# A change to a kernel

A Trainium2 kernel in raw Bass. Each change is traced through the code before it is run; then its result is given, and at the end why.

## The inputs

From the reference program:

~~~python
kernel_name = 'mk_seq_postln_d1_jaxref_r8_45a0e1'
~~~

The reference program's inputs, by name, type and shape:

~~~text
L0_attn_x: float32 [2, 1024, 128]
L0_attn_w_qkv: float32 [128, 384]
L0_attn_q_scale: float32 [8]
L0_attn_k_scale: float32 [8]
L0_attn_w_proj: float32 [128, 128]
L0_attn_b_proj: float32 [128]
L0_ffn_w1_w: float32 [512, 128]
L0_ffn_w1_s: float32 [512]
L0_ffn_w2_w: float32 [512, 128]
L0_ffn_w2_s: float32 [512]
L0_ffn_h1_w: float32 [512, 512]
L0_ffn_h1_s: float32 [512]
L0_ffn_h2_w: float32 [512, 512]
L0_ffn_h2_s: float32 [512]
L0_ffn_w3_w: float32 [128, 512]
L0_ffn_w3_s: float32 [128]
~~~

## The kernel

This version passes the check below. Parts that the changes do not touch are left out, as marked.

~~~python
from contextlib import ExitStack
import numpy as np
import concourse.bass as bass
from concourse import mybir
F32 = mybir.dt.float32
F32R = mybir.dt.float32r
BF16 = mybir.dt.bfloat16
I32 = mybir.dt.int32
ALU = mybir.AluOpType
ACT = mybir.ActivationFunctionType
AX = mybir.AxisListType
P = 128
BATCH, SEQ, DIM = 2, 1024, 128
HEADS, HD = 16, 8
TOK = BATCH * SEQ
HID = 512
CH = 512
NCH = TOK // CH
TILES = CH // P
HG = 4
NG = HEADS // HG
KT = SEQ // P
STEPS = NG * KT
BLOCKS = CH // 32
PARTS = 2
QROWS = PARTS * PARTS * HD
MPARTS = 3
HM = HID // P
VW = HD + 1
EPS_RMS, EPS_LN = 1e-6, 1e-5
LOGIT_BOUND = 60.0
MIX_FIRST = 19
MIX_CHUNK = 20
CHAIN_CHUNK = 29
C_S1, C_S2, C_H1, C_H2, C_W3 = 0, 4, 8, 12, 16
C_Q, C_QS, C_K, C_KS = 17, 18, 19, 20
C_QLOW, C_KLOW = 21, 22
NCOL = 23
C_S2H = NCOL
STORED = 16 * PARTS
LOADED = 16 * 3
ROWS_ONLY = 16 * 2
SHIFTED = 16 * HG
WARM = 8
KEEP_WARM = (5, 6, 2, 10, 2, 3)
WARM_STEPS = {28: 7}
ZERO_ROWS = 2
UP_SLOTS = (14, 16, 18, 20, 22, 24, 27, 28)
GATE_STEPS = (8, 10, 12, 15)
GATE_SLOTS = (21, 26, 32, 32)
HIDDEN_SLOTS = ((33, 36, 40, 42), (44, 48, 51, 52))
GELU_STEPS = (20, 26)
GELU_TILES = (((0,), (1,), (2,), (3,)), ((0, 1), (2, 3)))
ACTS = HM + len(GELU_TILES[0]) + len(GELU_TILES[1])
HELD_STEPS = (2, 14, 18, 19, 20, 22, 25, 29)
SPLIT_SLOTS = ((42, 42, 42, 43), (52, 52, 54, 55))
X_SLOT, DOWN_SLOT, Y_SLOT = 12, 56, 59
PROJ_SLOT = 5
Q, K, QS, KS, V = range(5)
W_AT = {K: 0, KS: P, Q: 2 * P, QS: 3 * P, V: 4 * P}
DIRECT = {0: 2, 2: 3, 4: 4, 8: 6, 12: 7}
LATE = ((1, Q), (2, K), (2, Q), (3, K), (3, Q))
TASKS = (("v", 1), ("proj", 0), ("swap", 0), ("var", 0),
# ... lines 64 to 67 left out
TASK_SLOTS = (5, 10, 18, 22, 23, 26, 30, 31, 34, 38, 40, 42, 46, 48, 50, 54, 56, 59, 62)
V_PAIR = 7
SQUARE_PAIRS = (11, 23, 31, 43, 51)
RINV_PAIRS = (22, 30, 38, 49, 57)
def tiles_in_turn(swaps):
    order, found = [0, 1, 2], []
    for u in range(2 * STEPS):
        if u in swaps:
            order[0], order[1] = order[1], order[0]
        found.append(order.pop(0))
        order.append(found[-1])
    assert found[-3:] == [0, 1, 2]
    return found
TILE_SWAPS = (43, 54)
TILE_OF = tiles_in_turn(TILE_SWAPS)
def gelu_count(layer, i):
    return HM + sum(len(GELU_TILES[n]) for n in range(layer)) + i + 1
def wait(eng, sem, count):
    if isinstance(count, int) and count <= 0:
        return
    eng.wait_ge(sem, count)
def build(nc, x_t, x_n, w_qkv, cols, scale_rows, bias, w_proj, w1, w2, h1, h2, w3, tables, means, eye, out):
    ctx = ExitStack()
    with ctx:
        def sb(name, shape, dt):
            return ctx.enter_context(nc.sbuf_tensor(name, shape, dt))
        def sem(name):
            return ctx.enter_context(nc.semaphore(name))
        q_scr = nc.dram_tensor("q_scr", [HEADS * QROWS, TOK], F32).ap()
        k_scr = nc.dram_tensor("k_scr", [HEADS * QROWS, TOK], F32).ap()
        m_scr = nc.dram_tensor("m_scr", [MPARTS, HEADS, TOK], BF16).ap()
# ... lines 99 to 101 left out
        col = sb("col", [P, NCOL + HM], F32)
# ... lines 103 to 106 left out
        x1, yo = (rope[:, i * CH:(i + 1) * CH].rearrange("p (t c) -> p t c", t=TILES) for i in (2, 3))
# ... lines 108 to 134 left out
        NW = 2 * HID + 2 * HM * HID + HM * P
        W1, W2, H1, H2, W3 = 0, HID, 2 * HID, 2 * HID + HM * HID, 2 * HID + 2 * HM * HID
        STAGE = HM * HID
# ... lines 138 to 140 left out
        act_o = ffn[:, 2 * HM * CH:3 * HM * CH]
        w_hi = sb("w_hi", [P, NW], F32R)
        w_lo = sb("w_lo", [P, NW], F32R)
        x_hi = sb("x_hi", [P, CH], F32R)
        x_lo = sb("x_lo", [P, CH], F32R)
        g_hi = sb("g_hi", [P, HM, CH], F32R)
        g_lo = sb("g_lo", [P, HM, CH], F32R)
# ... lines 148 to 154 left out
        MT = HG * TILES
# ... lines 156 to 160 left out
        ps = ctx.enter_context(nc.psum_tensor("ps", [P, 8, CH], F32))
        O_BANK, MIX_BANK = 6, 7
# ... lines 163 to 218 left out
        last_given = sem("last_given")
# ... lines 220 to 223 left out
        last_up = sem("last_up")
        last_read = sem("last_read")
        last_high = sem("last_high")
        last_high_act = sem("last_high_from_scalar")
        last_x_high = sem("last_x_high")
        last_hidden = sem("last_hidden")
        last_act = sem("last_act")
        last_split = sem("last_split")
# ... lines 232 to 239 left out
        max_chain = sem("max_chain")
        block = ctx.enter_context(nc.Block())
        R_PROJ, R_X, R_DOWN, R_Y = 0, 2, 4, 5
        G_ATTN, G_X, G_SPLIT, G_Y = 0, 2, 4, 6
        HT = TILES // 2
        HC = CH // 2
        def parts_of(t, at):
            return parts[:, t % 2].rearrange("p a (i q) -> p i a q", i=2)[:, at]
        def strips(scr, g):
            return scr.rearrange("(j r) t -> j r t", j=HG)[:, bass.ds(HD * PARTS * PARTS * g, HD * PARTS * PARTS)]
        def s_tile(u):
            return ps[:, 2 * TILE_OF[u]:2 * TILE_OF[u] + 2, :]
        @block.sync
        def _(sp):
            def load_x(t):
                sp.dma_start(xT[:, t * CH:(t + 1) * CH], x_t[:, t * CH:(t + 1) * CH]).then_inc(in_x[t], 16)
            def load_tables(n, t0, t1):
                sp.dma_start(rope_t[:, :, t0:t1], tables.rearrange("p (a t) -> p a t", a=2)[:, :, t0:t1]).then_inc(in_rope[n], 16)
            sp.dma_start(wq[:, 0:2 * P], w_qkv[:, 0:2 * P]).then_inc(in_wk, 16)
            load_tables(0, 0, HC)
            sp.dma_start(wq[:, 2 * P:4 * P], w_qkv[:, 2 * P:4 * P]).then_inc(in_wq, 16)
            load_tables(1, HC, CH)
            load_x(1)
            sp.dma_start(wq[:, 4 * P:5 * P], w_qkv[:, 4 * P:5 * P]).then_inc(in_wv, 16)
            load_tables(2, CH, SEQ)
# ... lines 265 to 270 left out
            def stored_rows(k_tiles, q_tiles):
                for t in k_tiles:
                    sp.wait_ge(k_out[t], STORED)
                for t in q_tiles:
                    sp.wait_ge(q_out[t], STORED)
            def load_rows(dst, scr, g, t0, count, signal):
                sp.dma_start(dst.bitcast(F32), strips(scr, g)[:, :, bass.ds(t0, count)]).then_inc(signal, 16)
            def load_group(c, g, shifted=False, values=True, free=True):
                slot = g % 2
                if free:
# ... lines 281 to 291 left out
            def maxima(n, c, g):
                sp.wait_ge(max_split, n + 1)
                load_rows(ka[:, 0], k_scr, g, c // 2 * SEQ, SEQ, max_in)
                load_rows(qa[:, 0], q_scr, g, c * CH, CH, max_in)
                sp.wait_ge(max_rows, n + 1)
                for i in range(MPARTS):
                    sp.dma_start(m_scr[i, bass.ds(HG * g, HG), bass.ds(c * CH, CH)],
                                 max_row[i * MT:(i + 1) * MT, :]).then_inc(max_stored, 16)
# ... lines 300 to 342 left out
        def _(pool):
            pool.dma_start(col[:, 0:NCOL], cols).then_inc(in_cols, 16)
            pool.dma_start(srow[:], scale_rows).then_inc(in_scales, 16)
            pool.memset(v_all[:], 1.0).then_inc(v_ones, 1)
            pool.memset(ones_k[:], 1.0).then_inc(ones_set, 1)
            pool.memset(mhalf[:], -0.5).then_inc(half_set, 1)
            pool.wait_ge(half_set, 1)
            def stage(dst, src, blocks, signal):
                pool.dma_start(dst.rearrange("p (k o) -> p k o", k=blocks), src.rearrange("(k p) o -> p k o", p=P)).then_inc(signal, 16)
            def store(n, t, at):
                rows = (k_scr, q_scr)[at][:, t * CH:(t + 1) * CH].rearrange("(r b a) t -> r b a t", b=PARTS, a=PARTS)
                for i in range(PARTS):
                    pool.wait_ge(parts_done, PARTS * n + i + 1)
                    pool.dma_start((rows[:, i, :, :], rows[:, :, i, :])[at],
                                 parts_of(t, at)[:, i:i + 1, :].bitcast(F32).to_broadcast([P, PARTS, CH])).then_inc((k_out, q_out)[at][t], 16)
            pool.wait_ge(qk_proj, 4)
            stage(h1_raw, h1, HM, in_h1)
            store(0, 0, 0)
            store(1, 0, 1)
            store(2, 1, 0)
            stage(h2_raw, h2, HM, in_h2)
            pool.wait_ge(h1_taken, 1)
            stage(w_raw[:, W1:W1 + HID], w1, 1, in_w123)
            stage(w_raw[:, W2:W2 + HID], w2, 1, in_w123)
            stage(w_raw[:, 2 * HID:2 * HID + HM * P], w3, HM, in_w123)
            store(3, 1, 1)
            store(4, 2, 0)
            store(5, 2, 1)
            store(6, 3, 0)
            store(7, 3, 1)
            def rsqrt(n):
                pool.wait_ge(var1, n + 1)
                pool.tensor_tensor(rs[:], ve[:], mhalf[:], ALU.pow).then_inc(rstd, 1)
            def finish(c):
                rsqrt(2 * c)
                rsqrt(2 * c + 1)
                pool.wait_ge(y_ready, c + 1)
                pool.dma_start(out.rearrange("(t p) c -> p t c", p=P)[:, bass.ds(c * TILES, TILES), :], yo).then_inc(stored, 16)
                pool.wait_ge(stored, 16 * (c + 1))
                pool.nop().then_inc(yo_free, 1)
            pool.nop().then_inc(yo_free, 1)
            with pool.Fori(0, NCH - 1) as c:
                finish(c)
            for n in range(4):
                tiles = slice((n % 2) * HT, (n % 2 + 1) * HT)
                pool.wait_ge(last_var, n + 1)
                pool.tensor_tensor(rs[:, tiles], ve[:, tiles], mhalf[:, tiles], ALU.pow).then_inc(last_rstd, 1)
        @block.tensor
        def _(pe):
            def proj(i, bank, t):
                return pe.matmul(bank, wq[:, W_AT[i]:W_AT[i] + P], xT[:, t * CH:(t + 1) * CH], start=True, stop=True)
            def proj_half(i, bank, hf):
                return pe.matmul(bank, wq[:, W_AT[i]:W_AT[i] + P], xT[:, hf * HC:(hf + 1) * HC], start=True, stop=True)
            def project_v(bank, t):
                for i in range(TILES):
                    mm = pe.matmul(bank[:, i * P:(i + 1) * P], xT[:, t * CH + i * P:t * CH + (i + 1) * P], wq[:, W_AT[V]:W_AT[V] + P],
                                   start=True, stop=True)
                return mm
            def variance(bank, squares):
                return pe.matmul(bank, mean8[:], squares, start=True, stop=True)
# ... lines 403 to 427 left out
            def values(c, step):
                g, kt = divmod(step, KT)
                pe.wait_ge(exp_done, 64 * c + 2 * step + 2)
                if kt == 0:
                    wait(pe, o_copied, 4 * c + g)
                for h in range(HG):
                    v = v_all[:, 0, g, kt, h, :] if isinstance(c, int) and c == 0 and g < 2 else va[:, g % 2, kt, h, :]
                    mm = pe.matmul(ps[32 * h:32 * h + VW, O_BANK, :], v, probs[:, step % 4, h, :],
                                   start=(kt == 0), stop=(kt == KT - 1))
                mm.then_inc(pv_done, 1)
            use = [0]
            def mix(base):
                n = use[0]
                use[0] += 1
                wait(pe, mix_free, base + n)
                return ps[:, MIX_BANK, :]
            def project(base, c):
                bank = mix(base)
                pe.wait_ge(attn_turned, c + 1)
                for i in range(TILES):
                    mm = pe.matmul(bank[:, i * P:(i + 1) * P], attnT[:, i * P:(i + 1) * P], wp[:], start=True, stop=True)
                mm.then_inc(mix_ready, 1)
            def x_transpose(base, c):
                bank = mix(base)
                pe.wait_ge(x1_ready, c + 1)
                for i in range(TILES):
                    mm = pe.transpose(bank[:, i * P:(i + 1) * P], x1[:, i, :], ident[:])
                mm.then_inc(mix_ready, 1)
            def w_at(col0):
                return w_hi[:, col0:col0 + P], w_lo[:, col0:col0 + P]
            def up(base, c, i, passes):
                m, w = i // 2, (W1, W2)[i % 2]
                bank = mix(base)
                pe.wait_ge(xs_ready, c + 1)
                todo = [(a, x) for a in w_at(w + m * P)[:1 + (passes > 2)] for x in (x_hi[:], x_lo[:])]
                for j, (a, x) in enumerate(todo):
                    mm = pe.matmul(bank, a, x, start=(j == 0), stop=(j == len(todo) - 1))
                mm.then_inc(mix_ready, 1)
            def from_tiles(bank, c, layer, w_of, first, passes):
                for k in range(HM):
                    if first:
                        pe.wait_ge(g_ready, 12 * c + HM * layer + k + 1)
                    todo = [(w, x) for w in w_at(w_of(k))[:1 + (passes > 2)] for x in (g_hi[:, k, :], g_lo[:, k, :])]
                    for i, (w, x) in enumerate(todo):
                        mm = pe.matmul(bank, w, x, start=(k == 0 and i == 0), stop=(k == HM - 1 and i == len(todo) - 1))
                mm.then_inc(mix_ready, 1)
            def hidden(base, c, layer, m, passes):
                from_tiles(mix(base), c, layer, lambda k: (H1, H2)[layer] + k * HID + m * P, m == 0, passes)
            def down(base, c, passes):
                from_tiles(mix(base), c, 2, lambda k: W3 + k * P, True, passes)
            def y_transpose(base, c):
                bank = mix(base)
                pe.wait_ge(yT_ready, c + 1)
                for i in range(TILES):
                    mm = pe.transpose(bank[:, i * P:(i + 1) * P], yT[:, i * P:(i + 1) * P], ident[:])
                mm.then_inc(mix_ready, 1)
            def ffn_at(base, c, slot, passes):
                if slot == PROJ_SLOT:
                    project(base, c)
                if slot == X_SLOT:
                    x_transpose(base, c)
                if slot in UP_SLOTS:
                    up(base, c, UP_SLOTS.index(slot), passes)
                for layer in range(2):
                    if slot in HIDDEN_SLOTS[layer]:
                        hidden(base, c, layer, HIDDEN_SLOTS[layer].index(slot), passes)
                if slot == DOWN_SLOT:
                    down(base, c, passes)
                if slot == Y_SLOT:
                    y_transpose(base, c)
# ... lines 498 to 515 left out
            def keep_warm(count, bank=MIX_BANK):
                for _ in range(count):
                    pe.matmul(ps[:, bank, :], warm[:, 0:P], warm[:], start=True, stop=True)
            def zero_rows(count):
                keep_warm(count, O_BANK)
            def first_chunk(shifted):
# ... lines 522 to 540 left out
                assert use[0] == len(TASKS) == MIX_FIRST
            def chunk(c, passes, shifted):
                base = MIX_CHUNK * (c - 1) + MIX_FIRST
                use[0], given = 0, 0
                for step in range(STEPS):
                    logits(c, step, 0, shifted)
                    if passes and step in WARM_STEPS:
                        pe.wait_ge(mix_free, base + use[0])
                        keep_warm(WARM_STEPS[step])
                    logits(c, step, 1, shifted)
                    ffn_at(base, c - 1, 2 * step, passes)
                    if step and step not in HELD_STEPS:
                        for done in range(given, step):
                            values(c, done)
                        given = step
                    elif not step:
                        values(c - 1, STEPS - 1)
                    ffn_at(base, c - 1, 2 * step + 1, passes)
            def last_layer(done, bank0, layer, w_of, tiles, passes):
                for k in range(HM):
                    order = [(m, part) for m in range(tiles) for part in range(2)]
                    if k < HM - 1:
                        order.sort(key=lambda at: at[1])
                    for n, (m, part) in enumerate(order):
                        if order.index((0, part)) == n:
                            if part:
                                pe.wait_ge(last_split, HM * layer + k + 1)
                            elif layer == 2 and k >= HM // 2:
                                pe.wait_ge(last_high_act, k - HM // 2 + 1)
                            else:
                                pe.wait_ge(last_high, HM * layer + k + 1)
                        if layer == 0 and k == 0 and part == 0:
                            pe.wait_ge(last_read, m // 2 + 1)
                        for i, a in enumerate(w_at(w_of(k, m))[:1 + (passes > 2)]):
                            mm = pe.matmul(ps[:, bank0 + m, :], a, (g_hi, g_lo)[part][:, k, :], start=(k == 0 and part == 0 and i == 0),
                                           stop=(k == HM - 1 and part == 1 and i == (passes > 2)))
                        if k == HM - 1 and part == 1:
                            mm.then_inc(done, 1)
            def last_chunk(passes):
                c = NCH - 1
                def turned(step, bank0, src, after=(0, 0)):
                    for hf in range(2):
                        pe.wait_ge(last_given, step + hf + 1)
                        for i in range(HT):
                            mm = pe.transpose(ps[:, bank0 + hf, i * P:(i + 1) * P], src(hf * HT + i), ident[:])
                        mm.then_inc(last_ready, 1)
                        keep_warm(after[hf])
                pe.wait_ge(mix_free, MIX_CHUNK * (NCH - 1) + MIX_FIRST)
                keep_warm(KEEP_WARM[0])
                values(c, STEPS - 1)
                keep_warm(KEEP_WARM[1])
                for hf in range(2):
                    pe.wait_ge(last_given, G_ATTN + hf + 1)
                    for i in range(HT):
                        mm = pe.matmul(ps[:, 4 + hf, i * P:(i + 1) * P], attnT[:, (hf * HT + i) * P:(hf * HT + i + 1) * P], wp[:],
                                       start=True, stop=True)
                    mm.then_inc(last_ready, 1)
                    keep_warm(KEEP_WARM[2 + hf])
                turned(G_X, 0, lambda i: x1[:, i, :], KEEP_WARM[4:6])
                pe.wait_ge(last_given, G_SPLIT + 2)
                for m in range(HM):
                    for i, w in enumerate((W1, W2)):
                        terms = [(a, x) for a in w_at(w + m * P)[:1 + (passes > 2)] for x in (x_hi[:], x_lo[:])]
                        for j, (a, x) in enumerate(terms):
                            mm = pe.matmul(ps[:, 2 * m + i, :], a, x, start=(j == 0), stop=(j == len(terms) - 1))
                        mm.then_inc(last_up, 1)
                last_layer(last_hidden, 0, 0, lambda k, m: H1 + k * HID + m * P, HM, passes)
                last_layer(last_hidden, HM, 1, lambda k, m: H2 + k * HID + m * P, HM, passes)
                last_layer(last_ready, 0, 2, lambda k, m: W3 + k * P, 1, passes)
                turned(G_Y, 1, lambda i: yT[:, i * P:(i + 1) * P])
            def later_chunks(passes, shifted):
                with pe.Fori(1, NCH) as c:
                    chunk(c, passes, shifted)
                    assert use[0] == MIX_CHUNK
                last_chunk(passes)
            pe.wait_ge(warm_set, 1)
            for _ in range(WARM):
                pe.matmul(ps[:, MIX_BANK, :], warm[:, 0:P], warm[:], start=True, stop=True)
            pe.wait_ge(in_wk, 16)
            pe.wait_ge(in_x_first, 16)
            proj_half(K, ps[:, 0, 0:HC], 0).then_inc(qk_proj, 1)
            proj_half(KS, ps[:, 1, 0:HC], 0).then_inc(qk_proj, 1)
            pe.wait_ge(in_means, 16)
            pe.wait_ge(sq_done, 1)
            variance(ps[:, 5, 0:HC], sq_k[:, 0:HC]).then_inc(var_ready, 1)
            pe.wait_ge(in_wq, 16)
            pe.wait_ge(in_x[0], 16)
            proj(Q, ps[:, 2, :], 0).then_inc(qk_proj, 1)
            proj(QS, ps[:, 3, :], 0).then_inc(qk_proj, 1)
            proj_half(K, ps[:, 4, 0:HC], 1).then_inc(qk_proj, 1)
            pe.wait_ge(ln_done, 1)
            proj_half(KS, ps[:, 5, 0:HC], 1).then_inc(qk_proj, 1)
            pe.wait_ge(sq_done, 2)
            pe.wait_ge(rot_done, 2)
# ... lines 635 to 641 left out
            pe.wait_ge(sq_done, 3)
            variance(ps[:, 0, 0:HC], sq_k[:, HC:CH]).then_inc(var_ready, 1)
            pe.wait_ge(v_evac, 1)
            pe.wait_ge(sq_done, 4)
# ... lines 646 to 690 left out
        def _(act):
            act.dma_start(xT[:, 0:HC], x_t[:, 0:HC]).then_inc(in_x_first, 16)
            act.dma_start(xT[:, HC:CH], x_t[:, HC:CH]).then_inc(in_x[0], 16)
            act.dma_start(mean8[:], means).then_inc(in_means, 16)
            act.preload_act_table_set("natural_log_exp_and_others")
            act.wait_ge(consts, 1)
            def square(bank, dst):
                nc.scalar.activation(dst, bank, ACT.Square).then_inc(sq_done, 1)
            def logarithm(n, bank, dst):
                act.wait_ge(var_ready, n)
                nc.scalar.activation(dst, bank, ACT.Ln, bias=eps_c[:]).then_inc(ln_done, 1)
            def inverse_root(ln, dst):
                act.wait_ge(ln_done, ln)
                nc.scalar.activation(dst, dst, ACT.Exp, scale=-0.5).then_inc(rinv_done, 1)
            def copy_v(t, bank):
                for i in range(TILES):
                    ins = nc.scalar.copy(v_all[:, 0, :, t * TILES + i, :, 0:HD],
                                         bank[:, i * P:(i + 1) * P].rearrange("p (g h d) -> p g h d", g=NG, h=HG))
                ins.then_inc(v_evac, 1)
# ... lines 710 to 728 left out
            def late_v(n):
                act.wait_ge(mix_ready, n + 1)
                copy_v(1, ps[:, MIX_BANK, :])
                act.wait_ge(v_evac, 2)
                act.nop().then_inc(mix_free, 1)
            def late_square(n):
                act.wait_ge(mix_ready, TASKS.index(("proj", n)) + 1)
                if n >= 2:
                    act.wait_ge(parts_done, PARTS * (n + 2))
                nc.scalar.activation(late_sets[n % 2][0], ps[:, MIX_BANK, :], ACT.Square).then_inc(late_sq, 1)
            def late_inverse_root(n):
                at = TASKS.index(("var", n))
                dst = late_sets[n % 2][0]
                act.wait_ge(mix_ready, at + 1)
                nc.scalar.activation(dst, ps[:, MIX_BANK, :], ACT.Ln, bias=eps_c[:]).then_inc(mix_free, 1)
                act.wait_ge(mix_free, at + 1)
                nc.scalar.activation(dst, dst, ACT.Exp, scale=-0.5).then_inc(rinv_done, 1)
            def exp(c, u):
                step, pair = divmod(u, 2)
                act.wait_ge(qk_ready, 64 * c + u + 1)
                if pair == 0:
                    wait(act, pv_done, 32 * c + step - 3)
                nc.scalar.activation(probs[:, step % 4, 2 * pair:2 * pair + 2, :], s_tile(u), ACT.Exp).then_inc(exp_done, 1)
            def gate(c, m):
                act.wait_ge(pre_ready, ACTS * c + m + 1)
                nc.scalar.activation(act_o[:, m * CH:(m + 1) * CH], pre_a[:, m * CH:(m + 1) * CH], ACT.Tanh, scale=0.5).then_inc(act_done, 1)
            def gelu(c, layer):
                for i, tiles in enumerate(GELU_TILES[layer]):
                    act.wait_ge(pre_ready, ACTS * c + gelu_count(layer, i))
                    cols = slice(tiles[0] * CH, (tiles[-1] + 1) * CH)
                    nc.scalar.activation(act_o[:, cols], pre_a[:, cols], ACT.Gelu).then_inc(act_done, 1)
            for u in range(2 * STEPS):
                exp(0, u)
                if u == V_PAIR:
                    late_v(TASKS.index(("v", 1)))
                if u in SQUARE_PAIRS:
                    late_square(SQUARE_PAIRS.index(u))
                if u in RINV_PAIRS:
                    late_inverse_root(RINV_PAIRS.index(u))
            act.preload_act_table_set("exp_and_others")
            with act.Fori(1, NCH) as c:
                for step in range(STEPS):
                    for pair in range(2):
                        exp(c, 2 * step + pair)
                    if step in GATE_STEPS:
                        gate(c - 1, GATE_STEPS.index(step))
                    if step in GELU_STEPS:
                        gelu(c - 1, GELU_STEPS.index(step))
            act.preload_act_table(ACT.Silu)
            for hf in range(2):
                act.wait_ge(last_ready, R_X + hf + 1)
                nc.scalar.copy(x_hi[:, hf * HC:(hf + 1) * HC], ps[:, hf, 0:HC]).then_inc(last_x_high, 1)
            for m in range(HM):
                act.wait_ge(last_up, 2 * m + 1)
                nc.scalar.activation(act_o[:, m * CH:(m + 1) * CH], ps[:, 2 * m, :], ACT.Silu, scale=col[:, C_S1 + m:C_S1 + m + 1]).then_inc(last_act, 1)
            act.preload_act_table(ACT.Gelu)
            for layer in range(2):
                for m in range(HM):
                    act.wait_ge(last_hidden, HM * layer + m + 1)
                    act.wait_ge(last_split, HM * layer + m + 1)
                    nc.scalar.activation(act_o[:, m * CH:(m + 1) * CH], ps[:, HM * layer + m, :], ACT.Gelu,
                                         scale=col[:, (C_H1, C_H2)[layer] + m:(C_H1, C_H2)[layer] + m + 1]).then_inc(last_act, 1)
            act.wait_ge(last_act, 3 * HM)
            for m in range(HM // 2, HM):
                nc.scalar.copy(g_hi[:, m, :], act_o[:, m * CH:(m + 1) * CH]).then_inc(last_high_act, 1)
        @block.vector
        def _(dve):
            links = [0]
            def link(ins, base):
                links[0] += 1
                ins.then_inc(chain, 1)
                dve.wait_ge(chain, base + links[0])
            nc.vector.memset(warm[:], 0.0).then_inc(warm_set, 1)
            nc.vector.memset(eps_c[:], EPS_RMS)
            nc.vector.memset(ones_c[:], 1.0).then_inc(consts, 1)
            dve.wait_ge(in_cols, 16)
            link(nc.vector.tensor_scalar(col[:, C_Q:C_QS + 1], col[:, C_Q:C_QS + 1], HD ** -0.5, None, ALU.mult), 0)
            nc.vector.tensor_scalar(col[:, C_S2H:C_S2H + HM], col[:, C_S2:C_S2 + HM], 0.5, None, ALU.mult)
            dve.wait_ge(in_scales, 16)
            for i in range(2):
# ... lines 809 to 814 left out
            def turned_by(bank, of, t, dst):
                table, at = ((cosT, (C_Q, C_K)), (sinT, (C_QS, C_KS)))[of >= QS]
                half = (t % 2) * CH
                return nc.vector.scalar_tensor_tensor(out=dst, in0=bank, scalar=col[:, at[of % 2]:at[of % 2] + 1],
                                                      in1=table[:, half:half + CH], op0=ALU.mult, op1=ALU.mult)
            def turned_half(bank, of, hf, dst):
                table, at = ((cosT, (C_Q, C_K)), (sinT, (C_QS, C_KS)))[of >= QS]
                return nc.vector.scalar_tensor_tensor(out=dst, in0=bank, scalar=col[:, at[of % 2]:at[of % 2] + 1],
                                                      in1=table[:, hf * HC:(hf + 1) * HC], op0=ALU.mult, op1=ALU.mult)
            def rope_of(count, h, rot, rinv, n):
                dve.wait_ge(rot_done, count)
                link(nc.vector.tensor_tensor(h, h, rot, ALU.add), 0)
                dve.wait_ge(rinv_done, n)
                link(nc.vector.tensor_tensor(h, h, rinv, ALU.mult), 0)
            written = [0]
            def direct_rows(h, lo, n, g, low, dst):
                src = spread[:, 0:n]
                wait(dve, direct, written[0])
                written[0] += 1
                link(nc.vector.stream_shuffle(src, h[:, lo:lo + n], [HD * g + m // 4 for m in range(32)]), 0)
                link(nc.vector.tensor_copy(x_hi[:, 0:n], src), 0)
                nc.vector.scalar_tensor_tensor(out=dst, in0=x_hi[:, 0:n].bitcast(F32), scalar=col[:, low:low + 1], in1=src,
                                               op0=ALU.mult, op1=ALU.add).then_inc(direct, 1)
            def rows_parts(n, t, at, h):
                if t >= 2:
                    dve.wait_ge((k_out, q_out)[at][t - 2], STORED)
                dst = parts_of(t, at)
                nc.vector.tensor_copy(dst[:, 0, :], h).then_inc(parts_done, 1)
                dve.wait_ge(parts_done, PARTS * n + 1)
                nc.vector.tensor_tensor(dst[:, 1, :], h, dst[:, 0, :].bitcast(F32), ALU.subtract).then_inc(parts_done, 1)
            first, second = slice(0, HC), slice(HC, CH)
            dve.wait_ge(qk_proj, 2)
# ... lines 847 to 877 left out
            def mixed(base):
                n = use[0]
                use[0] += 1
                dve.wait_ge(mix_ready, base + n + 1)
                return n
            mix_bank = ps[:, MIX_BANK, :]
            def turn_o(c, g):
                dve.wait_ge(pv_done, KT * (4 * c + g + 1))
                nc.vector.transpose(o_tok[:, g % 2, :], ps[:, O_BANK, :]).then_inc(o_copied, 1)
                dve.wait_ge(o_copied, 4 * c + g + 1)
            def normalise(cb, g, blocks=slice(0, BLOCKS)):
                o = o_tok[:, g % 2, :].rearrange("p (b r) -> p b r", r=32)[:, blocks]
                link(nc.vector.reciprocal(rden[:, blocks], o[:, :, HD]), cb)
                n = blocks.stop - blocks.start
                return nc.vector.tensor_tensor(attn[:, blocks, g * HD:(g + 1) * HD], o[:, :, 0:HD],
                                               rden[:, blocks, None].to_broadcast([P, n, HD]), ALU.mult)
            def turn_attention(c, cb):
                turn_o(c, NG - 1)
                link(normalise(cb, NG - 1), cb)
                nc.vector.transpose(attnT, attn[:].rearrange("p b r -> p (b r)")).then_inc(attn_turned, 1)
                dve.wait_ge(attn_turned, c + 1)
            def layer_norm(cb, src):
                for i in range(TILES):
                    ins = nc.vector.bn_stats(stats[:, i, :], src[:, i, :])
                link(ins, cb)
                nc.vector.memset(ve[:], 0.0)
                for i in range(TILES):
                    ins = nc.vector.bn_aggr(mv[:, i, :], stats[:, i, :])
                link(ins, cb)
                nc.vector.tensor_scalar(ve[:], mv[:, :, 1], EPS_LN, None, ALU.add).then_inc(var1, 1)
            def scale_rows_of(n, src, dst):
                dve.wait_ge(rstd, n)
                for i in range(TILES):
                    ins = nc.vector.tensor_scalar(dst[:, i, :], src[:, i, :], mv[:, i, 0:1], rs[:, i:i + 1],
                                                  ALU.subtract, ALU.mult)
                return ins
            def split(cb, src, hi, lo):
                link(nc.vector.tensor_copy(hi, src), cb)
                return nc.vector.tensor_tensor(lo, src, hi.bitcast(F32), ALU.subtract)
            def residual(base, cb, c):
                n = mixed(base)
                xr = xb[:].rearrange("p t c -> p (t c)")[:, bass.ds(c * CH, CH)]
                nc.vector.tensor_tensor(r1[:].rearrange("p t c -> p (t c)"), mix_bank, xr, ALU.add).then_inc(mix_free, 1)
                dve.wait_ge(mix_free, base + n + 1)
                layer_norm(cb, r1)
                scale_rows_of(2 * c + 1, r1, x1).then_inc(x1_ready, 1)
            def split_x(base, cb):
                n = mixed(base)
                split(cb, mix_bank, x_hi[:], x_lo[:]).then_inc(mix_free, 1)
                dve.wait_ge(mix_free, base + n + 1)
                dve.nop().then_inc(xs_ready, 1)
            def pre_activation(base, m, c0, signal, gated=False):
                n = mixed(base)
                a, b = (v[:, m * CH:(m + 1) * CH] for v in (pre_a, pre_b))
                if gated:
                    ins = nc.vector.scalar_tensor_tensor(out=b, in0=mix_bank, scalar=col[:, c0 + m:c0 + m + 1], in1=a,
                                                         op0=ALU.mult, op1=ALU.mult)
                else:
                    ins = nc.vector.tensor_scalar(a, mix_bank, col[:, c0 + m:c0 + m + 1], None, ALU.mult)
                ins.then_inc(mix_free, 1)
                if signal:
                    dve.wait_ge(mix_free, base + n + 1)
                    dve.nop().then_inc(pre_ready, 1)
            def split_tile(cb, m):
                cols_m = act_o[:, m * CH:(m + 1) * CH]
                return split(cb, cols_m, g_hi[:, m, :], g_lo[:, m, :])
            def gate(cb, c, m):
                a, b = (v[:, m * CH:(m + 1) * CH] for v in (act_o, pre_b))
                dve.wait_ge(act_done, ACTS * c + m + 1)
                link(nc.vector.scalar_tensor_tensor(out=a, in0=a, scalar=1.0, in1=b, op0=ALU.add, op1=ALU.mult), cb)
                split_tile(cb, m).then_inc(g_ready, 1)
            def gelu_split(cb, c, layer, m):
                i = next(i for i, tiles in enumerate(GELU_TILES[layer]) if m in tiles)
                dve.wait_ge(act_done, ACTS * c + gelu_count(layer, i))
                split_tile(cb, m).then_inc(g_ready, 1)
            def scale_y(base, c):
                n = mixed(base)
                nc.vector.tensor_scalar(yT, mix_bank, col[:, C_W3:C_W3 + 1], None, ALU.mult).then_inc(mix_free, 1)
                dve.wait_ge(mix_free, base + n + 1)
                dve.nop().then_inc(yT_ready, 1)
            def finish(base, cb, c):
                n = mixed(base)
                nc.vector.tensor_tensor(r1[:].rearrange("p t c -> p (t c)"), mix_bank,
                                        x1.rearrange("p t c -> p (t c)"), ALU.add).then_inc(mix_free, 1)
                dve.wait_ge(mix_free, base + n + 1)
                layer_norm(cb, r1)
                dve.wait_ge(yo_free, c + 1)
                scale_rows_of(2 * c + 2, r1, yo).then_inc(y_ready, 1)
            def ffn_at(base, cb, c, slot):
                if slot == PROJ_SLOT:
                    residual(base, cb, c)
                if slot == X_SLOT:
                    split_x(base, cb)
                if slot in UP_SLOTS:
                    i = UP_SLOTS.index(slot)
                    pre_activation(base, i // 2, (C_S1, C_S2H)[i % 2], i % 2 == 1, gated=i % 2 == 1)
                for m in range(HM):
                    if slot == GATE_SLOTS[m]:
                        gate(cb, c, m)
                for layer in range(2):
                    if slot in HIDDEN_SLOTS[layer]:
                        m = HIDDEN_SLOTS[layer].index(slot)
                        pre_activation(base, m, (C_H1, C_H2)[layer], any(m == tiles[-1] for tiles in GELU_TILES[layer]))
                    for m in range(HM):
                        if slot == SPLIT_SLOTS[layer][m]:
                            gelu_split(cb, c, layer, m)
                if slot == DOWN_SLOT:
                    scale_y(base, c)
                if slot == Y_SLOT:
                    finish(base, cb, c)
            def late_products(n):
                h = late_sets[n % 2][1]
                mixed(0)
                t, of = LATE[n]
                dve.wait_ge(late_sq, n + 1)
                turned_by(mix_bank, of, t, h).then_inc(mix_free, 1)
            def late_swap(n):
                t, of = LATE[n]
                k = mixed(0)
                use[0] += 1
                turned_by(mix_bank, of + QS, t, late_sets[n % 2][2]).then_inc(mix_free, 1)
                dve.wait_ge(mix_free, k + 1)
            def late_sum(n):
                h, rot = late_sets[n % 2][1:]
                link(nc.vector.tensor_tensor(h, h, rot, ALU.add), 0)
            def late_rows(n):
                a, h = late_sets[n % 2][:2]
                t, of = LATE[n]
                dve.wait_ge(rinv_done, 5 + n)
                link(nc.vector.tensor_tensor(h, h, a, ALU.mult), 0)
                rows_parts(3 + n, t, 1 - of, h)
            def late_v(t):
                k = mixed(0)
                for i in range(TILES):
                    ins = nc.vector.tensor_copy(v_all[:, t // 2, :, (t % 2) * TILES + i, :, 0:HD],
                                                mix_bank[:, i * P:(i + 1) * P].rearrange("p (g h d) -> p g h d", g=NG, h=HG))
                ins.then_inc(mix_free, 1)
                dve.wait_ge(mix_free, k + 1)
                dve.nop().then_inc(v_evac, 1)
            w_max = stats[:].rearrange("p t s -> p (t s)")
            def split_weights(raw, at, n):
                hi = w_hi[:, at:at + n]
                link(nc.vector.tensor_copy(hi, raw), 0)
                return nc.vector.tensor_tensor(w_lo[:, at:at + n], raw, hi.bitcast(F32), ALU.subtract)
            def largest_low(i, at, n):
                return nc.vector.tensor_reduce(w_max[:, i:i + 1], w_lo[:, at:at + n].bitcast(F32), AX.X, ALU.max, apply_absolute_value=True)
            def turn_group(g):
                turn_o(0, g)
                link(normalise(0, g), 0)
            def first_chunk():
                half = HM * HID // 2
                use[0] = 1
                def split_half(raw, at, i):
                    return split_weights(raw[:, i * half:(i + 1) * half], at + i * half, half)
                late_products(0)
# ... lines 1033 to 1079 left out
            def chunk(c, base, cb):
                for step in range(STEPS):
                    g, kt = divmod(step, KT)
                    ffn_at(base, cb, c - 1, 2 * step)
                    if kt == 0 and g:
                        turn_o(c, g - 1)
                        link(normalise(cb, g - 1), cb)
                    if step == 0:
                        turn_attention(c - 1, cb)
                    ffn_at(base, cb, c - 1, 2 * step + 1)
            def max_link(ins, n, k):
                ins.then_inc(max_chain, 1)
                dve.wait_ge(max_chain, 5 * n + k)
# ... lines 1093 to 1127 left out
            def last_norm(hf, a, b):
                tiles = range(hf * HT, (hf + 1) * HT)
                link(nc.vector.tensor_tensor(half_of(r1[:].rearrange("p t c -> p (t c)"), hf), a, b, ALU.add), cb)
                for i in tiles:
                    ins = nc.vector.bn_stats(stats[:, i, :], r1[:, i, :])
                link(ins, cb)
                for i in tiles:
                    ins = nc.vector.bn_aggr(mv[:, i, :], stats[:, i, :])
                link(ins, cb)
                nc.vector.tensor_scalar(ve[:, tiles[0]:tiles[-1] + 1], mv[:, tiles[0]:tiles[-1] + 1, 1], EPS_LN, None, ALU.add).then_inc(last_var, 1)
            def last_scaled(n, hf, dst):
                dve.wait_ge(last_rstd, n + 1)
                for i in range(hf * HT, (hf + 1) * HT):
                    ins = nc.vector.tensor_scalar(dst[:, i, :], r1[:, i, :], mv[:, i, 0:1], rs[:, i:i + 1], ALU.subtract, ALU.mult)
                return ins
            def last_split_tile(layer, m):
                src, hi, lo = act_o[:, m * CH:(m + 1) * CH], g_hi[:, m, :], g_lo[:, m, :]
                if layer == 2 and m >= HM // 2:
                    dve.wait_ge(last_high_act, m - HM // 2 + 1)
                else:
                    nc.vector.tensor_copy(hi, src).then_inc(last_high, 1)
                    dve.wait_ge(last_high, HM * layer + m + 1)
                nc.vector.tensor_tensor(lo, src, hi.bitcast(F32), ALU.subtract).then_inc(last_split, 1)
            dve.wait_ge(pv_done, KT * NG * NCH)
            a_tok = attn[:].rearrange("p b r -> p (b r)")
            for hf in range(2):
                blocks = slice(hf * BLOCKS // 2, (hf + 1) * BLOCKS // 2)
                link(nc.vector.transpose(half_of(o_tok[:, (NG - 1) % 2, :], hf), half_of(ps[:, O_BANK, :], hf)), cb)
                link(normalise(cb, NG - 1, blocks), cb)
                nc.vector.transpose(half_of(attnT, hf), half_of(a_tok, hf)).then_inc(last_given, 1)
            xr = xb[:, c * TILES:(c + 1) * TILES, :].rearrange("p t c -> p (t c)")
            for hf in range(2):
                dve.wait_ge(last_ready, R_PROJ + hf + 1)
                last_norm(hf, ps[:, 4 + hf, 0:HC], half_of(xr, hf))
            for hf in range(2):
                last_scaled(hf, hf, x1).then_inc(last_given, 1)
            for hf in range(2):
                dve.wait_ge(last_x_high, hf + 1)
                nc.vector.tensor_tensor(half_of(x_lo, hf), ps[:, hf, 0:HC], half_of(x_hi, hf).bitcast(F32), ALU.subtract).then_inc(last_given, 1)
            for m in range(HM):
                a = act_o[:, m * CH:(m + 1) * CH]
                dve.wait_ge(last_act, m + 1)
                dve.wait_ge(last_up, 2 * m + 2)
                nc.vector.scalar_tensor_tensor(out=a, in0=ps[:, 2 * m + 1, :], scalar=col[:, C_S2 + m:C_S2 + m + 1],
                                               in1=a, op0=ALU.mult, op1=ALU.mult).then_inc(last_read, 1)
                dve.wait_ge(last_read, m + 1)
                last_split_tile(0, m)
            for layer in range(2):
                for m in range(HM):
                    dve.wait_ge(last_act, HM * (layer + 1) + m + 1)
                    last_split_tile(layer + 1, m)
            dve.wait_ge(last_ready, R_DOWN + 1)
            for hf in range(2):
                nc.vector.tensor_scalar(half_of(yT, hf), half_of(ps[:, 0, :], hf), col[:, C_W3:C_W3 + 1], None, ALU.mult).then_inc(last_given, 1)
            for hf in range(2):
                dve.wait_ge(last_ready, R_Y + hf + 1)
# ... lines 1184 to 1187 left out
def kernel(**inputs):
# ... lines 1189 to 1209 left out
        "cols": np.concatenate([by_tile(a["ffn_w1_s"]), by_tile(a["ffn_w2_s"]), by_tile(a["ffn_h1_s"]), by_tile(a["ffn_h2_s"]),
                                a["ffn_w3_s"][:, None], q_s[:, None], q_s[swap][:, None], k_s[:, None], k_s[swap][:, None], q_low, k_low], axis=1),
# ... lines 1212 to 1220 left out
    for name, v in arrays.items():
        v = np.ascontiguousarray(v)
        sent[f"in_{name}"] = v
        args.append(nc.dram_tensor(f"in_{name}", v.shape, mybir.dt.from_np(v.dtype), kind="ExternalInput").ap())
    out = nc.dram_tensor("out_y", (TOK, DIM), F32, kind="ExternalOutput").ap()
# ... lines 1226 to 1229 left out
~~~

## The check

Each version is built for the chip and then run in the instruction-level simulator with its race detector on. The run must end, and the outputs must be finite and agree with the reference within bounds. A version can fail by a data race, a semaphore race, a deadlock, NaN or inf, wrong values, a read of memory that it has not written, or a refusal by the build. The simulator fills memory that was never written with NaN and refuses most reads of bytes that still belong to an earlier tile.

## Change 1, to the kernel above

~~~diff
--- before.py
+++ after.py
@@ -42,7 +42,9 @@
 ROWS_ONLY = 16 * 2
 SHIFTED = 16 * HG
 WARM = 8
-KEEP_WARM = (5, 6, 2, 10, 2, 3)
+KEEP_WARM = (5, 6, 2, 10, 2, 0)
+X_BANK = 4
+UP_IN_HALVES = 2
 WARM_STEPS = {28: 7}
 ZERO_ROWS = 2
 UP_SLOTS = (14, 16, 18, 20, 22, 24, 27, 28)
@@ -557,25 +559,26 @@
                         values(c - 1, STEPS - 1)
                     ffn_at(base, c - 1, 2 * step + 1, passes)
             def last_layer(done, bank0, layer, w_of, tiles, passes):
-                for k in range(HM):
-                    order = [(m, part) for m in range(tiles) for part in range(2)]
-                    if k < HM - 1:
-                        order.sort(key=lambda at: at[1])
-                    for n, (m, part) in enumerate(order):
-                        if order.index((0, part)) == n:
-                            if part:
-                                pe.wait_ge(last_split, HM * layer + k + 1)
-                            elif layer == 2 and k >= HM // 2:
-                                pe.wait_ge(last_high_act, k - HM // 2 + 1)
-                            else:
-                                pe.wait_ge(last_high, HM * layer + k + 1)
-                        if layer == 0 and k == 0 and part == 0:
-                            pe.wait_ge(last_read, m // 2 + 1)
-                        for i, a in enumerate(w_at(w_of(k, m))[:1 + (passes > 2)]):
-                            mm = pe.matmul(ps[:, bank0 + m, :], a, (g_hi, g_lo)[part][:, k, :], start=(k == 0 and part == 0 and i == 0),
-                                           stop=(k == HM - 1 and part == 1 and i == (passes > 2)))
-                        if k == HM - 1 and part == 1:
-                            mm.then_inc(done, 1)
+                apart = HM - 2 if layer == 1 else HM - 1
+                order = [(k, m, part) for k in range(apart) for part in range(2) for m in range(tiles)]
+                order += [(k, m, part) for m in range(tiles) for k in range(apart, HM) for part in range(2)]
+                met = set()
+                for k, m, part in order:
+                    if (k, part) not in met:
+                        met.add((k, part))
+                        if part:
+                            pe.wait_ge(last_split, HM * layer + k + 1)
+                        elif layer == 2 and k >= HM // 2:
+                            pe.wait_ge(last_high_act, k - HM // 2 + 1)
+                        else:
+                            pe.wait_ge(last_high, HM * layer + k + 1)
+                    if layer == 0 and k == 0 and part == 0:
+                        pe.wait_ge(last_read, m // 2 + 1)
+                    for i, a in enumerate(w_at(w_of(k, m))[:1 + (passes > 2)]):
+                        mm = pe.matmul(ps[:, bank0 + m, :], a, (g_hi, g_lo)[part][:, k, :], start=(k == 0 and part == 0 and i == 0),
+                                       stop=(k == HM - 1 and part == 1 and i == (passes > 2)))
+                    if k == HM - 1 and part == 1:
+                        mm.then_inc(done, 1)
             def last_chunk(passes):
                 c = NCH - 1
                 def turned(step, bank0, src, after=(0, 0)):
@@ -596,14 +599,20 @@
                                        start=True, stop=True)
                     mm.then_inc(last_ready, 1)
                     keep_warm(KEEP_WARM[2 + hf])
-                turned(G_X, 0, lambda i: x1[:, i, :], KEEP_WARM[4:6])
-                pe.wait_ge(last_given, G_SPLIT + 2)
-                for m in range(HM):
+                turned(G_X, X_BANK, lambda i: x1[:, i, :], KEEP_WARM[4:6])
+                def last_up_of(m, cols, done):
                     for i, w in enumerate((W1, W2)):
-                        terms = [(a, x) for a in w_at(w + m * P)[:1 + (passes > 2)] for x in (x_hi[:], x_lo[:])]
+                        terms = [(a, x) for a in w_at(w + m * P)[:1 + (passes > 2)] for x in (x_hi[:, cols], x_lo[:, cols])]
                         for j, (a, x) in enumerate(terms):
-                            mm = pe.matmul(ps[:, 2 * m + i, :], a, x, start=(j == 0), stop=(j == len(terms) - 1))
-                        mm.then_inc(last_up, 1)
+                            mm = pe.matmul(ps[:, 2 * m + i, cols], a, x, start=(j == 0), stop=(j == len(terms) - 1))
+                        if done:
+                            mm.then_inc(last_up, 1)
+                for hf in range(2):
+                    pe.wait_ge(last_given, G_SPLIT + hf + 1)
+                    for m in range(UP_IN_HALVES):
+                        last_up_of(m, slice(hf * HC, (hf + 1) * HC), hf == 1)
+                for m in range(UP_IN_HALVES, HM):
+                    last_up_of(m, slice(0, CH), True)
                 last_layer(last_hidden, 0, 0, lambda k, m: H1 + k * HID + m * P, HM, passes)
                 last_layer(last_hidden, HM, 1, lambda k, m: H2 + k * HID + m * P, HM, passes)
                 last_layer(last_ready, 0, 2, lambda k, m: W3 + k * P, 1, passes)
@@ -777,20 +786,23 @@
             act.preload_act_table(ACT.Silu)
             for hf in range(2):
                 act.wait_ge(last_ready, R_X + hf + 1)
-                nc.scalar.copy(x_hi[:, hf * HC:(hf + 1) * HC], ps[:, hf, 0:HC]).then_inc(last_x_high, 1)
+                nc.scalar.copy(x_hi[:, hf * HC:(hf + 1) * HC], ps[:, X_BANK + hf, 0:HC]).then_inc(last_x_high, 1)
             for m in range(HM):
                 act.wait_ge(last_up, 2 * m + 1)
                 nc.scalar.activation(act_o[:, m * CH:(m + 1) * CH], ps[:, 2 * m, :], ACT.Silu, scale=col[:, C_S1 + m:C_S1 + m + 1]).then_inc(last_act, 1)
             act.preload_act_table(ACT.Gelu)
-            for layer in range(2):
-                for m in range(HM):
-                    act.wait_ge(last_hidden, HM * layer + m + 1)
-                    act.wait_ge(last_split, HM * layer + m + 1)
-                    nc.scalar.activation(act_o[:, m * CH:(m + 1) * CH], ps[:, HM * layer + m, :], ACT.Gelu,
-                                         scale=col[:, (C_H1, C_H2)[layer] + m:(C_H1, C_H2)[layer] + m + 1]).then_inc(last_act, 1)
-            act.wait_ge(last_act, 3 * HM)
-            for m in range(HM // 2, HM):
-                nc.scalar.copy(g_hi[:, m, :], act_o[:, m * CH:(m + 1) * CH]).then_inc(last_high_act, 1)
+            def last_gelu(layer, m):
+                act.wait_ge(last_hidden, HM * layer + m + 1)
+                act.wait_ge(last_split, HM * layer + m + 1)
+                nc.scalar.activation(act_o[:, m * CH:(m + 1) * CH], ps[:, HM * layer + m, :], ACT.Gelu,
+                                     scale=col[:, (C_H1, C_H2)[layer] + m:(C_H1, C_H2)[layer] + m + 1]).then_inc(last_act, 1)
+            for m in range(HM):
+                last_gelu(0, m)
+            for m in range(HM):
+                last_gelu(1, m)
+                if m >= HM // 2:
+                    act.wait_ge(last_act, 2 * HM + m + 1)
+                    nc.scalar.copy(g_hi[:, m, :], act_o[:, m * CH:(m + 1) * CH]).then_inc(last_high_act, 1)
         @block.vector
         def _(dve):
             links = [0]
@@ -1163,7 +1175,7 @@
                 last_scaled(hf, hf, x1).then_inc(last_given, 1)
             for hf in range(2):
                 dve.wait_ge(last_x_high, hf + 1)
-                nc.vector.tensor_tensor(half_of(x_lo, hf), ps[:, hf, 0:HC], half_of(x_hi, hf).bitcast(F32), ALU.subtract).then_inc(last_given, 1)
+                nc.vector.tensor_tensor(half_of(x_lo, hf), ps[:, X_BANK + hf, 0:HC], half_of(x_hi, hf).bitcast(F32), ALU.subtract).then_inc(last_given, 1)
             for m in range(HM):
                 a = act_o[:, m * CH:(m + 1) * CH]
                 dve.wait_ge(last_act, m + 1)
~~~

### Trace

1. The diff in order.
 - Constants: `KEEP_WARM[5]` goes from 3 to 0, and `X_BANK = 4` and `UP_IN_HALVES = 2` are new.
 - `last_layer`: new matmul order over (k, m, part). It touches PSUM banks bank0+m, `g_hi`/`g_lo`, and waits on `last_high`, `last_high_act`, `last_split`, `last_read`.
 - `last_chunk`: the x1 transposes go to banks 4 and 5. The up projections of m=0,1 run in column halves, signalled by `last_up` and gated by `last_given`.
 - Scalar: `x_hi` copies read banks 4, 5. The layer-1 gelu loop now interleaves the `g_hi` copies (m=2,3) that raise `last_high_act`.
 - Vector: the `x_lo` subtraction reads banks 4, 5.

2. Constants. `keep_warm(0)` runs no matmul, so the warm matmuls after the second transpose half vanish. They carried no increment, so no wait goes with them.

3. Do the transposes into banks 4, 5 overwrite projections still being read? The projections in `ps[:, 4 + hf, ...]` are read by `last_norm(hf, ps[:, 4 + hf, 0:HC], ...)`, whose first `link` waits for completion. Both `last_norm` calls precede both `last_scaled` calls on the vector queue. The transposes wait `last_given` 3 and 4 (G_X=2), raised by `last_scaled`. Both reads are therefore finished; closed by those two waits.

4. Banks 0..3 for the early up matmuls. hf=0 waits `last_given` 5 (G_SPLIT+1), raised by the vector subtraction into `x_lo[:, 0:256]`, which itself waited `last_x_high` 1. So `x_hi[:, 0:256]` and `x_lo[:, 0:256]` are both written. Meanwhile scalar and vector may still read bank 5, but PE writes only banks 0,1,2,3. Just before, banks 0..3 held the logits tiles read by `exp`. `values(c, STEPS - 1)` waits `exp_done` 64c+64, so these are over.

5. Can the second half's `start=True` destroy the first half? Bank 0 columns 0:256 are complete (start through stop) before columns 256:512 start. The Trainium skill's PSUM page says that a starting matmul clears written bits over the bank, not data, and the first group has no matmul left to come. The two-half split keeps its values.

6. Counts of `last_up`: only hf==1 increments, m=0 giving 1,2 and m=1 giving 3,4. The whole-width calls m=2,3 give 5..8. Scalar waits 2m+1 and vector 2m+2, which match. Banks 4..7 are first written by m=2,3 after the wait on `last_given` 6, when scalar's copy of bank 5 (`last_x_high` 2) and vector's read are both done. Scalar's Silu of bank 0 begins after bank 0's final up-projection matmul, so it meets no up-projection write there.

7. Order in `last_layer` for layer 0: apart=3. k=0,1,2 go part 0 over m=0..3, then part 1. Then, for each m, k=3 parts 0 and 1. This is the former sequence, with the same first-met waits: `last_high` 1..4, `last_split` 1..4, and `last_read` m//2+1 at k=0 part 0. Layer 2 (tiles=1) likewise has apart=3, waits `last_high` 9, 10, `last_high_act` 1, 2 and `last_split` 9..12.

8. Layer 1: apart=2. k=0 and k=1 run over all m. The tail is
 (2,0,0),(2,0,1),(3,0,0),(3,0,1), then the same four for m=1, m=2 and m=3.
 `last_hidden` rises to 5, 6, 7, 8 at (3,m,1). Accumulation starts at k=0 part 0 and stops at k=3 part 1 in bank 4+m, so sums are complete. `last_split` 8 is awaited at (3,0,1); vector raises it after layer-0 gelu, which depends only on layer 0. No cycle appears.

9. Does any engine overwrite `g_hi`/`g_lo` tiles that this tail still reads? For k=0 and 1, all reads precede the whole tail, so `last_hidden` 5 covers them. Tile k=2 is read by PE for m=3 at (2,3,0) and (2,3,1), which are issued after (3,2,1), the instruction that raises `last_hidden` to 7.

10. The writers of tile 2 for the next layer. Scalar at m=2: `last_gelu(1, 2)` waits `last_hidden` 4+2+1=7 and `last_split` 7, raises `last_act` to 4+4+3=11, then `act.wait_ge(last_act, 2 * HM + m + 1)` waits 11 and `nc.scalar.copy(g_hi[:, 2, :], ...)` writes. The strongest PE fact known here is `last_hidden` 7. PE's matmul (2,3,0), which reads `g_hi[:, 2, :]` as moving operand, lies after that increment and signals nothing before `last_hidden` 8. The copy and that read are unordered.

11. Could another wait supply the order? `last_split` 7 comes from vector's layer-0 split of tile 2, raised before PE could even reach (2,0,1). `last_act` is scalar's own count. Gelu m=3, which waits `last_hidden` 8, comes after the copy on scalar's queue. Formerly the copy waited `last_act` 12, reached only after gelu m=3 and hence after `last_hidden` 8. That protection is gone. The previous PE order also had k=2 wholly finished before any `last_hidden` of the layer, and that is gone as well.

12. The low part has the same gap. `last_split_tile(2, 2)` on vector waits `last_act` 11 and `last_high_act` 1, then writes `g_lo[:, 2, :]`, while PE's (2,3,1) reads it. Again only `last_hidden` 7 stands behind it. Tile 3 is safe: its copy follows gelu m=3 and so `last_hidden` 8.

13. In time, the gelu of 512 columns lasts a while, so PE may usually have read tile 2 already. That is timing and not order: the skill's overview page says engines run in parallel and synchronise only through semaphores. Values might well come out right, but a detector of unordered accesses has a pair to report.

14. Other progress: vector reaches (2,2) after (2,0),(2,1), and scalar raises `last_high_act` 1 before waiting for `last_hidden` 8. PE's m=3 group needs nothing from these, so no deadlock. Operand kinds and engines are as before, and no buffer grows.

15. Weighing: bank moves, halves and counts close. The open fault is scalar's write of `g_hi[:, 2, :]` against PE's m=3, k=2 read in layer 1, joined by vector's write of `g_lo[:, 2, :]`. It is present on every schedule as a missing order. The forecast is a data race.

Verdict before the run: it fails with a data race (chance of passing: 6 in 100).

### Result

The version failed with a data race.

~~~text
RaceCondition: Single-core race (core 0)
WRITE(g_hi) without proper synchronization with prior op READ(g_hi) which is PE instruction #1519, but this WRITE is only synchronized with PE instructions through #1518.
Prior Instruction I-1960 :  PE Matmult out=[dt.float32@ps_set+3584:[[4096, 128], [1, 512]]] in=[dt.float32r@g_hi_set+1024:[[2048, 128], [1, 512]], dt.float32r@w_hi_set+4480:[[5632, 128], [1, 128]]] start_tensor_calc=False stop_tensor_calc=False tile_size=(128, 128) tile_position=(0, 0) 
Current Instruction I-5742 : ACT TensorCopy wait:S[last_act]>=11 out=[dt.float32r@g_hi_set+1024:[[2048, 128], [1, 512]]] in=[dt.float32@ffn_set+5120:[[6144, 128], [1, 512]]]  update:S[last_high_from_scalar]++1
~~~

## Trying a fix

Steps 10 and 12 found this: `g_hi_set+1024` is tile 2, `ps_set+3584` is bank 7, and PE #1519 lies one past the known #1518. Waiting for `last_hidden` 8 before the copy covers the `g_lo` write through `last_high_act`, and keeps both new orders.

~~~diff
--- before.py
+++ after.py
@@ -802,4 +802,5 @@
                 last_gelu(1, m)
                 if m >= HM // 2:
+                    act.wait_ge(last_hidden, 2 * HM)
                     act.wait_ge(last_act, 2 * HM + m + 1)
                     nc.scalar.copy(g_hi[:, m, :], act_o[:, m * CH:(m + 1) * CH]).then_inc(last_high_act, 1)
~~~

`last_hidden` reaches 8 at the last matmul of layer 1, after every read of tile 2, so the copy and the vector write behind `last_high_act` 1 are both ordered. PE needs no `last_high_act` before that count, so no cycle arises. For tile 3 the wait is already met. The remaining risk is a fault in the moved banks or the half-width up projections that the first one hid; the counts there close. Chance of passing: 93 in 100.

The patched version passed the check.

The run confirms, on the path that it took, that `act.wait_ge(last_hidden, 2 * HM)` closes the reported pair and that the bank moves and half-width projections hid no second fault that the check reports; the patched version was not run on a chip. It cures the fault: 8 is the first PE count after the m=3 read. It gives up the overlap of tile 2's copy with the m=3 matmuls. The `g_lo` order was not tested alone.

## Why change 1 failed

The rule is the message's: a write must be synchronised with another engine's prior reads of the same bytes. Before the change, the copies followed `act.wait_ge(last_act, 3 * HM)`, and all k=2 matmuls preceded the first increment of layer 1.

A chip has no order here either. The overview skill page calls unsynchronised access to the same memory a real hazard. Whether the copy would actually overtake the read is not run.

The trace in hindsight. The forecast was right. Step 10 decided it, and step 11 correctly named the protection that was lost. The result confirms the `g_hi` pair of step 10. The `g_lo` pair of step 12 is not named by the message and not run separately, though the code bears it out; in the patched version that write waits for `last_high_act` 1, which now comes after `last_hidden` 8. In step 6, "first written" is true of banks 4..7 only among the up projections: the attention projections and the x1 transposes wrote banks 4 and 5 before, as step 3 has it, and `values` and `keep_warm` wrote banks 6 and 7. The conclusion stands, because `last_given` 6 comes after the earlier reads of all four.

To carry over. When a matmul loop whose outputs share an operand tile is reordered, or a writer of that tile is moved earlier, check that something the writer waits for, directly or through another engine, comes after the tile's last read for every output, and not only after the last matmul of one output.
